# A change to a kernel

A Trainium2 kernel in raw Bass. Each change is traced through the code before it is run; then its result is given, and at the end why.

## The inputs

From the reference program:

~~~python
kernel_name = 'mk_gnn_ffn_d4_gnn_r16_9f5d5f'
~~~

The reference program's inputs, by name, type and shape:

~~~text
x: float32 [625, 768]
src: int32 [10000]
dst: int32 [10000]
edge_type_3: int32 [10000]
node_type_3: int32 [625]
L0_gnn_t: float32 []
L0_gnn_W1: float32 [768, 1536]
L0_gnn_b1: float32 [1536]
L0_gnn_bn_gamma: float32 [1536]
L0_gnn_bn_beta: float32 [1536]
L0_gnn_bn_mean: float32 [1536]
L0_gnn_bn_var: float32 [1536]
L0_gnn_W2: float32 [1536, 768]
L0_gnn_b2: float32 [768]
L0_ffn_gate_w: float32 [8, 768]
L0_ffn_w1: float32 [8, 768, 192]
L0_ffn_b1: float32 [8, 192]
L0_ffn_w2: float32 [8, 192, 768]
L0_ffn_b2: float32 [8, 768]
L1_gnn_W1: float32 [768, 768]
L1_gnn_b1: float32 [768]
L1_gnn_W2: float32 [768, 768]
L1_gnn_b2: float32 [768]
L1_ffn_router_w: float32 [8, 768]
L1_ffn_w1: float32 [8, 128, 768]
L1_ffn_w2: float32 [8, 768, 128]
L2_gnn_W1: float32 [1024, 768]
L2_gnn_att_src1: float32 [8, 128]
L2_gnn_att_dst1: float32 [8, 128]
L2_gnn_b1: float32 [1024]
L2_gnn_W2: float32 [768, 1024]
L2_gnn_att_src2: float32 [1, 768]
L2_gnn_att_dst2: float32 [1, 768]
L2_gnn_b2: float32 [768]
L2_ffn_slot_params: float32 [768, 8, 4]
L2_ffn_scale: float32 []
L2_ffn_W_down: float32 [8, 768, 96]
L2_ffn_b_down: float32 [8, 96]
L2_ffn_W_up: float32 [8, 96, 768]
L2_ffn_b_up: float32 [8, 768]
L3_gnn_node_emb: float32 [3, 128]
L3_gnn_w_rel1: float32 [3, 896, 896]
L3_gnn_w_root1: float32 [896, 896]
L3_gnn_b1: float32 [896]
L3_gnn_w_rel2: float32 [3, 896, 768]
L3_gnn_w_root2: float32 [896, 768]
L3_gnn_b2: float32 [768]
L3_gnn_w_rel3: float32 [3, 768, 768]
L3_gnn_w_root3: float32 [768, 768]
L3_gnn_b3: float32 [768]
L3_ffn_gate_w: float32 [8, 768]
L3_ffn_w1: float32 [8, 768, 192]
L3_ffn_b1: float32 [8, 192]
L3_ffn_w2: float32 [8, 192, 768]
L3_ffn_b2: float32 [8, 768]
~~~

## The kernel

This version passes the check below. Parts that the changes do not touch are left out, as marked.

~~~python
import numpy as np
import concourse.bass as bass
import concourse.mybir as mybir
from concourse.alu_op_type import AluOpType as ALU
from contextlib import ExitStack
f32, f32r = mybir.dt.float32, mybir.dt.float32r
bf16, i16, i32, u32 = mybir.dt.bfloat16, mybir.dt.int16, mybir.dt.int32, mybir.dt.uint32
ACT = mybir.ActivationFunctionType
AX = mybir.AxisListType
P = 128
NODES, D = 625, 768
NT, TN = 5, 125
NP = NODES + 1
CH = [(0, 314), (314, 312)]
KD = D // P
EDGES = 10000
ET = EDGES // TN
HALF = NP // 2
FRACTION = 2.0 ** -12
SPAN_TILES = (28, 28, 24)
SPANS = len(SPAN_TILES)
SPAN_FIRST = tuple(sum(SPAN_TILES[:i]) for i in range(SPANS))
OFFSET = 0.4375
# ... lines 24 to 29 stand in the diff
K1 = D1 // P
RELS = 3
# ... lines 32 to 41 left out
LN_EPS = 1e-5
# ... lines 43 to 45 left out
DOWN = {
# ... lines 47 to 51 left out
def down_units(key):
    k, _, chunks, per = DOWN[key]
# ... lines 54 to 60 left out
FIRST_UNIT, at = {}, 0
for kind, key in SEQ_A + SEQ_B + SEQ_C:
# ... lines 63 to 67 left out
COLS, at = {}, 0
# ... lines 69 to 78 left out
def plan_groups():
# ... lines 80 to 82 left out
    def add(label, idx, sem, value):
        where[label, idx] = len(groups)
        groups.append((sem, value))
        closing.append((label, idx))
    def turned_behind(label, sem, following, first=0, between=None):
# ... lines 88 to 91 left out
        for n in range(NT):
            add(label, NT + n, sem, first + NT + n + 1)
# ... lines 94 to 101 left out
    def several(label, n, sem, first=0, per=1):
        for i in range(n):
            add(label, i, sem, first + (i + 1) * per)
    def sweep(label, before_last=()):
        for i in range(SPANS * NT):
# ... lines 107 to 113 stand in the diff
        for j in range(jobs + lag):
            if j < jobs:
# ... lines 116 to 178 left out
    several("f2_combineT", 2, "f2_combineT_read")
    several("f2_tilde", 1, "f2_tilde_read")
    several("f2_hidden", 1, "f2_hidden_read")
# ... lines 182 to 194 stand in the diff
            several(f"{key}_agg{r}", 2 * k, f"{key}_low", 2 * k * r)
            if key == "g3c" and r == RELS - 1:
# ... lines 197 to 202 left out
def families():
    table = {}
    def family(kind, totals):
        base = 0
        for layer, total in totals:
            table[layer + "_" + kind] = (kind, base)
            base += total
    def each(layers, total):
        return [(s, total) for s in layers.split()]
# ... lines 212 to 214 left out
    for kind in ("aggregated", "centre"):
# ... lines 216 to 229 left out
    for kind, n in (("routed", 1), ("routerT_read", 2), ("shifted", 1), ("exp", 1), ("probs", 1), ("combine", 4),
                    ("cT_pad", 1), ("combineT", NT), ("cpad_clear", 1)):
        family(kind, each("f0 f1 f3", n))
    family("bias_full", [("g0", 16), ("f0", 64), ("g1", 16), ("g1b", 16), ("g2", 16), ("f2", 16), ("g3a", 16),
# ... lines 234 to 249 stand in the diff
        family(kind, [("g2p", HEADS * NT), ("g2q", NT)])
    family("asT_read", [("g2p", 8), ("g2q", 2)])
    for kind, n in (("uvT_read", 4), ("uv", 2), ("pads", 2)):
# ... lines 253 to 255 left out
def network(nc, x_in, edges_in, wa, wb, wc, cols_in, bias_in, rows_in, att_in, scalars_in, w_down_in,
            w_up_in, emb_in, types_in, out):
    ctx = ExitStack()
    with ctx:
        sems = {}
        def S(event):
            name = FAMILY.get(event, (event, 0))[0]
            if name not in sems:
                sems[name] = ctx.enter_context(nc.semaphore(name))
            return sems[name]
        def E(event, count):
            return S(event), count + FAMILY.get(event, (event, 0))[1]
# ... lines 268 to 271 left out
        def up32(n):
            return -(-n // 32) * 32
# ... lines 274 to 279 left out
        def at_(name, shape, dt, off):
            return nc.alloc_sbuf_tensor_at(name, shape, dt, offset=off)
# ... lines 282 to 284 left out
        XT = region(2 * up32(K1 * NP * 4) + 64)
        HT = region(2 * 12 * NP * 4)
        NM = region(2 * NT * D1 * 4)
        xt_lo_off = XT + up32(K1 * NP * 4)
# ... lines 289 to 291 left out
        nm_hi = at_("nm_hi", [TN, NT, D1], f32r, NM)
        nm_lo = at_("nm_lo", [TN, NT, D1], f32r, NM + NT * D1 * 4)
# ... lines 294 to 300 left out
        acc = at_("acc", [TN, NT, D1], f32, HT)
        rel = at_("rel", [TN, RELS, NT, NP], f32r, HT + 17920)
        OH = HT + 17920 + up32(RELS * NT * NP * 4)
        assert OH <= NM
        OSLOTS = 4
# ... lines 306 to 322 left out
        adj = new("adj", [TN, NT, NP], f32r)
# ... lines 324 to 327 left out
        bias = at_("bias", [P, D1], f32, bias_off)
        bias8 = at_("bias8", [P, D], f32, bias_off)
        TSLOTS = 6
        tmp_off = region(TSLOTS * CH[0][1] * 4)
        tmp = at_("tmp", [P, TSLOTS, CH[0][1]], f32, tmp_off)
        iota = new("iota", [TN, NP], i16)
# ... lines 334 to 351 left out
        edge = new("edge", [TN, 3, ET])
# ... lines 353 to 355 left out
        def sm(n):
            a = used_small[0]
            used_small[0] += n
            assert used_small[0] <= SMALL
            return small[:, a:a + n]
        stats, moments, rstd = sm(NT * 12), sm(NT * 2), sm(NT)
        t_col, slot_scale, tiny, rounder, unrounder = (sm(1) for _ in range(5))
# ... lines 363 to 366 left out
        logit8, prob8, hot8, top8, idx8f = (sm(NT * 8) for _ in range(5))
        sum8, run8 = sm(NT), sm(8)
        unfraction, t_eps, centre = sm(1), sm(1), sm(NT)
# ... lines 370 to 376 stand in the diff
        emb = at_("emb", [RELS, TYPE_DIM], f32, tmp_off + 3200)
        asT = at_("asT", [2, NP], f32, gat_small)
        uT = at_("uT", [HEADS, NP], f32, gat_small + up32(NP * 4))
# ... lines 380 to 404 left out
        slot_out = f2_new("slot_out", [SLOTS, D])
        col_peak, col_sum = f2_new("col_peak", [TN, NT]), f2_new("col_sum", [TN, NT])
# ... lines 407 to 422 stand in the diff
        banks = [ctx.enter_context(nc.psum_tensor(f"bank{b}", [P, 512], f32)) for b in range(8)]
# ... lines 424 to 429 stand in the diff
        def await_group(engine, label, i):
            engine.wait_ge(*E("group_closed", CLOSED[label, i] + 1))
        def f(ap):
            return ap.bitcast(f32)
# ... lines 434 to 446 left out
        def _(sp):
# ... lines 448 to 529 left out
        def _(act):
# ... lines 531 to 549 left out
            def normal_rows(s):
                for n in range(NT + TURN_LAG):
                    if n < NT:
                        act.wait_ge(*E(s + "_aggregated", n + 1))
                        act.activation(rstd[0:TN, n:n + 1], moments[0:TN, 2 * n + 1:2 * n + 2], ACT.Sqrt,
                                       bias=ln_eps[0:TN]).then_inc(S(s + "_std"), 1)
                        act.wait_ge(*E(s + "_centre", n + 1))
                        act.activation(rows_of[s][:, n], x[0:TN, n], ACT.Identity, bias=centre[0:TN, n:n + 1],
                                       scale=rstd[0:TN, n:n + 1]).then_inc(S(s + "_xn"), 1)
# ... lines 559 to 563 left out
            def nodes_high(full, width, src, high, before=0):
                for n in range(NT):
                    act.wait_ge(*E(full, before + n + 1))
                    act.activation(nm_hi[:, n, 0:width], src[:, n, 0:width], ACT.Copy).then_inc(S(high), 1)
# ... lines 568 to 573 left out
            def counts(label, target, span):
                for s in range(NT):
# ... lines 576 to 587 stand in the diff
                    act.wait_ge(*E(label + "_rounded", s + 1))
                    act.activation(target[:, s, 0:HALF], rounded[:, s], ACT.Identity, bias=unrounder[0:TN]
# ... lines 590 to 597 stand in the diff
                for j in range(jobs + TSLOTS - 1):
                    if j < jobs:
# ... lines 600 to 602 left out
                        if j >= TSLOTS:
                            act.wait_ge(*E(s + "_low", j - TSLOTS + 1))
# ... lines 605 to 789 left out
            act.dma_start(node_type_i[:], types_in.to_broadcast([RELS, NODES])).then_inc(S("types_loaded"), 16)
# ... lines 791 to 802 left out
            fill_bias("g3a_bias_full", 4, D1)
# ... lines 804 to 816 stand in the diff
                if key == "g3a":
# ... lines 818 to 827 left out
        def _(dve):
            done = [0]
            def link(ins):
                done[0] += 1
                ins.then_inc(S("dve_step"), 1)
                dve.wait_ge(*E("dve_step", done[0]))
            TT, TS, STT = dve.tensor_tensor, dve.tensor_scalar, dve.scalar_tensor_tensor
            def node_stats(n, c):
                return dve.bn_stats(stats[0:TN, 12 * n + 6 * c:12 * n + 6 * c + 6], x[0:TN, n, c * 384:(c + 1) * 384])
            def layer_norm(s, dst, measured=False, factor=None):
                if not measured:
                    for n in range(NT):
                        for c in range(2):
                            last = node_stats(n, c)
                    link(last)
                for n in range(NT):
                    last = dve.bn_aggr(moments[0:TN, 2 * n:2 * n + 2], stats[0:TN, 12 * n:12 * n + 12])
                link(last)
                TS(rstd[0:TN], moments[0:TN].rearrange("p (n k) -> p n k", k=2)[:, :, 1], LN_EPS, None, ALU.add
                   ).then_inc(S(s + "_var"), 1)
                dve.wait_ge(*E(s + "_std", 1))
                link(dve.reciprocal(rstd[0:TN], rstd[0:TN]))
                if factor is not None:
                    link(TT(rstd[0:TN], rstd[0:TN], factor[0:TN], ALU.mult))
                for n in range(NT):
                    TS(dst(n), x[0:TN, n], moments[0:TN, 2 * n:2 * n + 1], rstd[0:TN, n:n + 1], ALU.subtract, ALU.mult
                       ).then_inc(S(s + "_xn"), 1)
# ... lines 855 to 893 left out
            def clear_pad(name):
                dve.memset(f(xT_hi[:, :, NODES:NP]), 0.0).then_inc(S(name), 1)
                dve.memset(f(xT_lo[:, :, NODES:NP]), 0.0).then_inc(S(name), 1)
            def xT_low_half(label, k):
                clear_pad(label + "_pad")
                for i in range(2 * NT):
# ... lines 900 to 902 left out
                    TT(xT_lo[:, a:b, at], bank(label, i)[:, 0:(b - a) * TN].rearrange("p (k n) -> p k n", n=TN),
                       f(xT_hi[:, a:b, at]), ALU.subtract).then_inc(S(label + "_low"), 1)
            def nodes_low(width, src, high, low):
                for n in range(NT):
# ... lines 907 to 923 stand in the diff
                    TS(dst_hot[0:TN, k], iota[:, 0:HALF + 1], dst_place[:, t:t + 1], dst_adds[:, t:t + 1],
                       ALU.is_equal, ALU.mult).then_inc(S(label + "_hot"), 1)
                def settle(label, target, span):
                    for s in range(NT):
# ... lines 928 to 989 stand in the diff
                    ft, (c0, cn) = i // 2, CH[i % 2]
                    dve.wait_ge(*E(key + "_high", first + i + 1))
                    TT(xT_lo[:, ft, c0:c0 + cn], bank(label, i)[:, 0:cn], f(xT_hi[:, ft, c0:c0 + cn]), ALU.subtract
                       ).then_inc(S(key + "_low"), 1)
            def add_to_nodes(s, label, factor=None, between=None, tile=None):
# ... lines 995 to 1101 left out
            def clear_before(s, event, count):
                dve.wait_ge(*E(event, count))
                dve.memset(cpad[:], 0.0).then_inc(S(s + "_cpad_clear"), 1)
                dve.memset(f(cT[:, NODES:NP]), 0.0).then_inc(S(s + "_cT_pad"), 1)
                clear_pad(s + "_xT_pad")
            def expert_layer(s, tiles, tile=None):
# ... lines 1108 to 1114 left out
                    clear_pad("g2_xT_pad")
                add_to_nodes(s, s + "_down", tile=tile)
# ... lines 1117 to 1128 stand in the diff
            TS(sign, is_low, -2.0, 1.0, ALU.mult, ALU.add)
            def products(n):
                dve.wait_ge(*E("g0_exp", n + 1))
                STT(msg[:, n], msg[:, n], 1e-7, e_full[n % 2][:], ALU.add, ALU.mult).then_inc(S("g0_num_full"), 1)
                dve.wait_ge(*E("g0_exp_high", n + 1))
                TT(e_lo[:, n], e_full[n % 2][:], f(e_hi[:, n]), ALU.subtract).then_inc(S("g0_exp_low"), 1)
            def messages(span, q):
# ... lines 1136 to 1164 left out
                elif (span, q) == (2, 0):
# ... lines 1166 to 1168 left out
                    await_group(dve, "g0_maxB", 0)
                    STT(peak_all[0:TN, 1:2], bank("g0_maxB", 0)[0:TN, 0:1], -1.0, t_eps[0:TN], ALU.mult, ALU.add
# ... lines 1171 to 1177 stand in the diff
                TT(nm_lo[:, n, 0:D], msg[:, n], f(nm_hi[:, n, 0:D]), ALU.subtract).then_inc(S("g0_num_low"), 1)
            def columns():
                dve.wait_ge(*E("gates_high", 1))
                TT(gates[:, :, 1], cols[:, COLS["f0_gate"][0]:COLS["f3_gate"][1]].rearrange("p (k e) -> p k e", e=EXPERTS),
                   f(gates[:, :, 0]), ALU.subtract).then_inc(S("gates_split"), 1)
# ... lines 1183 to 1188 left out
            await_group(dve, "A", SPANS * NT - 1)
            dve.memset(f(xT_hi[:, :, NODES:NP]), 0.0).then_inc(S("g0_xT_pad"), 1)
# ... lines 1191 to 1193 left out
            for j in range(2 * KD + 1):
                if j < 2 * KD:
                    (c0, cn), ft = CH[j // KD], j % KD
                    at, T, R = slice(c0, c0 + cn), tmp[:, j % 2, 0:cn], tmp[:, 2 + j % 2, 0:cn]
# ... lines 1198 to 1453 left out
            TS(logitsT[:, 0:NODES], logitsT[:, 0:NODES], row_sum[:], None, ALU.mult).then_inc(S("f2_dispatchT"), 1)
            await_group(dve, "f2_dispatch", 0)
            dve.tensor_copy(dispatch[:].rearrange("p n s -> p (n s)"), bank("f2_dispatch", 0)[0:TN, 0:NT * SLOTS]
                            ).then_inc(S("f2_dispatch_read"), 1)
            for i, (a, b) in enumerate(((0, 4), (4, NT))):
# ... lines 1459 to 1482 stand in the diff
               ).then_inc(S("f2_hidden_read"), 1)
            for n in range(NT):
                await_group(dve, "g3_emb", n)
                dve.tensor_copy(acc[:, n, D:D1], bank("g3_emb", n)[0:TN, 0:TYPE_DIM]).then_inc(S("g3_emb_low"), 1)
            for c in range(2):
# ... lines 1488 to 1501 stand in the diff
                TS(inv, bank("g3_deg", r)[0:TN, 0:2 * NT].rearrange("p (n k) -> p n k", k=2)[:, :, 0], 1.0, None,
                   ALU.max).then_inc(S("g3_deg_read"), 1)
                dve.wait_ge(*E("g3_deg_read", r + 1))
# ... lines 1505 to 1511 stand in the diff
                    at = slice(n * TN, (n + 1) * TN)
                    dve.wait_ge(*E(key + "_hT_high", i + 1))
# ... lines 1514 to 1529 stand in the diff
                dve.wait_ge(*E(key + "_bias_full", 16))
                for i in range(2 * NT):
                    n, c = i % NT, i // NT
                    at = slice(c * width, (c + 1) * width)
# ... lines 1534 to 1539 stand in the diff
                    messages_low(key, f"{key}_agg{r}", k, 2 * k * r)
                    dve.wait_ge(*E(key + "_acc", 2 * NT * (r + 1)))
                    for i in range(2 * NT):
# ... lines 1543 to 1545 left out
                        STT(acc[:, n, at], bank(f"{key}_rel{r}", i)[0:TN, 0:width],
                            rel_inv[0:TN, r * NT + n:r * NT + n + 1], acc[:, n, at], ALU.mult, ALU.add
                            ).then_inc(S(key + "_acc"), 1)
                        if r == RELS - 1:
                            dve.wait_ge(*E(key + "_acc", 2 * NT * (r + 1) + i + 1))
                            if key != "g3c":
                                TS(acc[:, n, at], acc[:, n, at], 0.0, None, ALU.max
                                   ).then_inc(S({"g3a": "g3b", "g3b": "g3c"}[key] + "_nodes"), 1)
# ... lines 1554 to 1565 left out
        def _(pe):
            def open_bank(label, i):
                g = WHERE[label, i]
                if g >= 8:
                    pe.wait_ge(*E(*GROUPS[g - 8]))
                return banks[g % 8]
            closed = [0]
            def close(ins, label, i):
                assert CLOSED[label, i] == closed[0], (label, i)
                closed[0] += 1
                ins.then_inc(S("group_closed"), 1)
# ... lines 1577 to 1660 left out
            def of_rel(r):
                return lambda s, c0, cn: rel[:, r, s, c0:c0 + cn]
            def count_edges(label, before_last=None):
                def step(span, t, k, first=False, last_tile=False):
                    pe.wait_ge(*E(label + "_hot", t * 2 + (2 + 2 * SPAN_FIRST[span])))
                    rows = slice(0, TN + 1 if first else TN)
                    for s in range(NT):
                        if first:
                            open_bank(label, span * NT + s)
                        ins = pe.matmul(bank(label, span * NT + s)[0:TN, 0:HALF + 1],
                                        src_hot[rows, k, s * TN:(s + 1) * TN], dst_hot[rows, k],
                                        start=first, stop=last_tile)
                        if last_tile:
                            close(ins, label, span * NT + s)
                    if not last_tile:
                        ins.then_inc(S(label + "_hot_used"), 1)
                for span, tiles in enumerate(SPAN_TILES):
                    if span == SPANS - 1 and before_last:
                        before_last()
                    for t in range(OSLOTS):
                        step(span, t, t, first=t == 0)
                    with pe.Fori(1, tiles // OSLOTS - 1) as q:
                        for k in range(OSLOTS):
                            step(span, q * OSLOTS + k, k)
                    for k in range(OSLOTS):
                        step(span, tiles - OSLOTS + k, k, last_tile=k == OSLOTS - 1)
            def degrees(label, i, counts_of):
                dst = open_bank(label, i)
                for n in range(NT):
                    for s in range(NT):
                        last = pe.matmul(dst[0:TN, 2 * n:2 * n + 2], counts_of(s, n * TN, TN), ones_r[0:TN, 0:2],
                                         start=s == 0, stop=s == NT - 1)
                close(last, label, i)
# ... lines 1694 to 1970 left out
            for c in range(2):
                for n in range(NT):
# ... lines 1973 to 1993 stand in the diff
                        degrees("g3_deg", r, of_rel(r))
                    gather(f"{key}_agg{r}", k, of_rel(r), key + "_nodes", lambda j, s: s + 1 if j == 0 else 0)
                    first = 2 * k * r
                    down(key, f"{key}_rel{r}", xT_hi, xT_lo,
                         lambda t: pe.wait_ge(*E(key + "_low", first + 2 * t + 2)), feed=r + 1,
# ... lines 1999 to 2011 left out
def laid_out(i):
# ... lines 2013 to 2015 left out
    def tiles(v):
# ... lines 2017 to 2023 left out
    for key, n in feeds.items():
# ... lines 2025 to 2071 left out
~~~

## The check

Each version is built for the chip and then run in the instruction-level simulator with its race detector on. The run must end, and the outputs must be finite and agree with the reference within bounds. A version can fail by a data race, a semaphore race, a deadlock, NaN or inf, wrong values, a read of memory that it has not written, or a refusal by the build. The simulator fills memory that was never written with NaN and refuses most reads of bytes that still belong to an earlier tile.

## Change 1, to the kernel above

~~~diff
--- before.py
+++ after.py
@@ -24,6 +24,20 @@
 assert sum(SPAN_TILES) == ET and SPANS == 3 and SPAN_TILES[-1] // 4 > 5
 assert max(SPAN_TILES) * TN < 4096 and max(SPAN_TILES) * TN * FRACTION - OFFSET < 0.5
 ROUNDER = 1.5 * 2.0 ** 23
+R_SLOTS = 8
+R_WIDE = 456
+R_NARROW = NP - R_WIDE
+R_BANKS = ((0, 1, True), (0, 3, False), (1, 2, True), (2, 3, True), (3, 4, True), (3, 5, False), (4, 5, True))
+R_STAGGER = (0, 1, 3, 4, 6, 7, 9)
+R_ENDS = (20, 49)
+R_RANKS = len(R_BANKS)
+R_DRAINS = SPANS * R_RANKS
+def r_first(p, r):
+    return R_ENDS[p - 1] + R_STAGGER[r] + 1 if p else 0
+def r_last(p, r):
+    return R_ENDS[p] + R_STAGGER[r] if p < SPANS - 1 else ET - 1
+assert 3 * R_NARROW <= 512 and all((r_last(p, r) - r_first(p, r) + 1) * TN * FRACTION - OFFSET < 0.5
+                                   for p in range(SPANS) for r in range(R_RANKS))
 LASTS = (SPANS - 1) * 5
 TYPE_DIM = 128
 D1 = D + TYPE_DIM
@@ -107,7 +121,7 @@
             if i == LASTS:
                 for group in before_last:
                     add(*group)
-            add(label, i, label + "_counted", i + 1)
+            add(label, i, label + "_settled", i + 1)
     def ffn(f, tiles):
         several(f + "_routerT", 2, f + "_routerT_read")
         jobs, lag = 2 * tiles, EXPERT_LAG
@@ -182,13 +196,12 @@
     several("g3_emb", NT, "g3_emb_low")
     several("f2_up", 2, "f2_up_read")
     several("f2_down", 2 * NT, "f2_x")
-    for r in range(RELS - 1):
-        sweep(f"R{r}")
+    several("R", R_DRAINS, "R_taken")
     for key, k in (("g3a", K1), ("g3b", K1), ("g3c", KD)):
         several(key + "_hT", 2 * NT, key + "_hT_low")
+        several(key + "_root", 2 * NT, key + "_acc", 0)
         if key == "g3a":
             several("g3_deg", RELS - 1, "g3_deg_read")
-        several(key + "_root", 2 * NT, key + "_acc", 0)
         for r in range(RELS):
             if key == "g3a" and r == RELS - 1:
                 add("g3_deg", r, "g3_deg_read", r + 1)
@@ -234,16 +247,12 @@
                          ("g3b", 16), ("g3c", 16), ("f3", 64)])
     family("rows_clear", each("f0 f3", 1))
     family("rows_split", each("f0 f3", 3))
-    family("hot", each("A R0 R1", 2 * ET))
-    family("hot_used", each("A R0 R1", ET - SPANS))
-    for kind in ("rounded", "counted"):
-        family(kind, each("A R0 R1", SPANS * NT))
-    family("whole", each("A R0 R1", NT))
-    family("whole_added", each("A R0 R1", LASTS))
-    family("fraction_added", each("A R0 R1", LASTS))
-    family("counts_ready", each("A R0 R1", NT))
     family("nodes", each("g3b g3c", 2 * NT))
     family("acc", each("g3a g3b g3c", 2 * NT * FEEDS))
+    for kind, a, r in (("hot", 2 * ET, 2 * ET), ("hot_used", ET - SPANS, ET - SPANS), ("rounded", SPANS * NT, R_DRAINS),
+                       ("whole", NT, R_RANKS), ("settled", SPANS * NT, R_DRAINS), ("counts_ready", NT, R_RANKS),
+                       ("fraction", LASTS, R_RANKS)):
+        family(kind, [("A", a), ("R", r)])
     for kind, n in (("asB_read", 2), ("max_done", NT), ("uvB_read", 4), ("shift", NT), ("leaky", NT), ):
         family(kind, [("g2p", n * HEADS), ("g2q", n)])
     for kind in ("powers", "prob"):
@@ -370,7 +379,7 @@
         is_low, sign, ln_eps = sm(1), sm(1), sm(1)
         sel8 = sm(SLOTS)
         a_src, a_dst, a_src5, a_max = (sm(NT * 8) for _ in range(4))
-        no_edge, slot_sum = sm(NT), sm(KD * 4)
+        no_edge, slot_sum, unoffset = sm(NT), sm(KD * 4), sm(1)
         a_part = sm(NT * 4)
         rstd_1 = a_part[:, 0:NT]
         idx8 = new("idx8", [P, NT * 8], u32)
@@ -407,16 +416,21 @@
         row_peak, row_sum = f2_new("row_peak", [SLOTS, 1]), f2_new("row_sum", [SLOTS, 1])
         f2_junk = f2_new("f2_junk", [TN, D])
         node_type_i = at_("node_type_i", [RELS, NODES], i32, tmp_off)
-        types = at_("types", [TN, ET], f32, xt_lo_off + 6400)
-        src_plus = at_("src_plus", [TN, ET], f32, xt_lo_off + 6400 + 320)
-        rel_source = at_("rel_source", [TN, RELS - 1, ET], f32, xt_lo_off + 6400 + 640)
+        r_src = at_("r_src", [P, R_SLOTS, NODES], bf16, XT)
+        r_dst = at_("r_dst", [P, R_SLOTS, NP], bf16, XT + up32(R_SLOTS * NODES * 2))
+        r_fraction = at_("r_fraction", [TN, 2 + NT * NP], f32, HT + 17920 + NT * NP * 4 - 8)[:, 2:].rearrange(
+            "p (n k) -> p n k", n=NT)
+        r_value = at_("r_value", [TN, 2, ET], f32, xt_lo_off + up32(KD * NP * 4) + 1024)
+        r_zeros = at_("r_zeros", [P, 3 * R_NARROW], bf16, XT + up32(R_SLOTS * NODES * 2) + up32(R_SLOTS * NP * 2))
+        r_taken = at_("r_taken", [TN, R_RANKS, 512], f32, HT + 42976)
+        r_rounded = at_("r_rounded", [TN, 3, 512], f32, tmp_off)
+        assert 42976 + R_RANKS * 2048 <= 2 * 12 * NP * 4 and 3 * 2048 <= TSLOTS * CH[0][1] * 4
         rounded = at_("rounded", [TN, NT, HALF], f32, tmp_off)
         assert NT * HALF * 4 <= TSLOTS * CH[0][1] * 4
         parts_off = XT + up32(OSLOTS * (NODES + 2 * HALF) * 2) + 704
         fraction_parts = at_("fraction_parts", [TN, NT, HALF], f32, up32(parts_off))
         assert up32(parts_off) + NT * HALF * 4 <= xt_lo_off
-        fraction_sums = {"A": at_("fraction_sums_A", [TN, NT, HALF], f32, HT + 52224),
-                         "R": at_("fraction_sums_R", [TN, NT, HALF], f32, xt_lo_off)}
+        fraction_sums = at_("fraction_sums", [TN, NT, HALF], f32, HT + 52224)
         dst_place = at_("dst_place", [TN, ET], f32, XT + up32(OSLOTS * (NODES + 2 * HALF) * 2) + 64)
         dst_adds = at_("dst_adds", [TN, ET], f32, XT + up32(OSLOTS * (NODES + 2 * HALF) * 2) + 64 + 320)
         type_hot = at_("type_hot", [RELS, NODES], f32, tmp_off + 3712)
@@ -424,6 +438,14 @@
         block = ctx.enter_context(nc.Block())
         def bank(label, i):
             return banks[WHERE[label, i] % 8]
+        def r_view(buffer, d):
+            s0, s1, wide = R_BANKS[d % R_RANKS]
+            if wide:
+                return buffer[0:TN, 0:R_WIDE]
+            return buffer[0:TN, 0:(s1 - s0) * R_NARROW].rearrange("p (s n) -> p s n", n=R_NARROW)
+        def r_target(counts, d):
+            s0, s1, wide = R_BANKS[d % R_RANKS]
+            return counts[:, s0, 0:R_WIDE] if wide else counts[:, s0:s1, R_WIDE:NP]
         def col(name, i=None):
             a, b = COLS[name]
             return cols[:, a:b] if i is None else cols[:, a + i:a + i + 1]
@@ -576,12 +598,10 @@
                     i = span * NT + s
                     await_group(act, label, i)
                     if span == 1:
-                        act.wait_ge(*E(label + "_counted", s + 1))
+                        act.wait_ge(*E(label + "_settled", s + 1))
                         act.wait_ge(*E(label + "_whole", s + 1))
                     elif span > 1:
                         act.wait_ge(*E(label + "_whole_added", i - 2 * NT + 1))
-                    elif label == "R1":
-                        act.wait_ge(*E("R0_whole_added", LASTS - NT + s + 1))
                     act.activation(rounded[:, s], bank(label, i)[0:TN, 0:HALF], ACT.Identity,
                                    bias=rounder[0:TN]).then_inc(S(label + "_rounded"), 1)
                 for s in range(NT if span == 0 else 0):
@@ -590,8 +610,8 @@
                                    ).then_inc(S(label + "_whole"), 1)
             def second_half(label, target):
                 for s in range(NT):
-                    act.wait_ge(*E(label + "_fraction_added", LASTS - NT + s + 1))
-                    act.activation(target[:, s, HALF:NP], fraction_sums[label[0]][:, s], ACT.Identity,
+                    act.wait_ge(*E(label + "_fraction", LASTS - NT + s + 1))
+                    act.activation(target[:, s, HALF:NP], fraction_sums[:, s], ACT.Identity,
                                    bias=unfraction[0:TN], scale=-1 / FRACTION).then_inc(S(label + "_counts_ready"), 1)
             def hidden(s, tiles, func, scale_bias, full):
                 jobs = 2 * tiles
@@ -804,13 +824,41 @@
             root_of_variance("g3")
             act.wait_ge(*E("g3_emb_low", NT))
             nodes_high("g3_xn", D1, acc, "g3a_nodes_high")
-            for r in range(RELS - 1):
-                for span in range(SPANS):
-                    counts(f"R{r}", rel[:, r], span)
-                second_half(f"R{r}", rel[:, r])
+            def take(d):
+                await_group(act, "R", d)
+                if d >= R_RANKS:
+                    act.wait_ge(*E("R_settled", d - R_RANKS + 1))
+                act.activation(r_view(r_taken[:, d % R_RANKS], d), r_view(bank("R", d), d), ACT.Identity,
+                               bias=unoffset[0:TN]).then_inc(S("R_taken"), 1)
+            def round_taken(d):
+                act.wait_ge(*E("R_taken", d + 1))
+                if d >= 3:
+                    act.wait_ge(*E("R_settled", d - 2))
+                act.activation(r_view(r_rounded[:, d % 3], d), r_view(r_taken[:, d % R_RANKS], d), ACT.Identity,
+                               bias=rounder[0:TN]).then_inc(S("R_rounded"), 1)
+            for d in range(R_DRAINS - R_RANKS):
+                take(d)
+                round_taken(d)
+                if d < R_RANKS:
+                    act.wait_ge(*E("R_rounded", d + 1))
+                    act.activation(r_target(rel[:, 0], d), r_view(r_rounded[:, d % 3], d), ACT.Identity, bias=unrounder[0:TN]
+                                   ).then_inc(S("R_whole"), 1)
+            for d in range(R_DRAINS - R_RANKS, R_DRAINS):
+                take(d)
+            def last_counts():
+                for d in range(R_DRAINS - R_RANKS, R_DRAINS + 2):
+                    if d < R_DRAINS:
+                        round_taken(d)
+                    if d >= R_DRAINS - R_RANKS + 2:
+                        i = d - 2
+                        act.wait_ge(*E("R_fraction", i - R_RANKS + 1))
+                        act.activation(r_target(rel[:, 1], i), r_target(r_fraction, i), ACT.Identity, bias=unfraction[0:TN],
+                                       scale=-1 / FRACTION).then_inc(S("R_counts_ready"), 1)
             for key, k, full in (("g3a", K1, "g3_xn"), ("g3b", K1, "g3b_nodes"), ("g3c", KD, "g3c_nodes")):
                 xT_high(key + "_hT", k)
-                if key != "g3a":
+                if key == "g3a":
+                    last_counts()
+                else:
                     nodes_high(full, k * P, acc, key + "_nodes_high", NT)
                 for r in range(RELS):
                     messages_high(key, f"{key}_agg{r}", k)
@@ -907,17 +955,17 @@
                     dve.wait_ge(*E(high, n + 1))
                     TT(nm_lo[:, n, 0:width], src[:, n, 0:width], f(nm_hi[:, n, 0:width]), ALU.subtract
                        ).then_inc(S(low), 1)
-            def split_destinations(before):
+            def split_destinations():
                 link(TS(dst_adds[:], edge[:, 1], float(HALF), None, ALU.is_ge))
                 TS(dst_place[:], dst_adds[:], -float(HALF), None, ALU.mult).then_inc(S("dst_split"), 1)
-                dve.wait_ge(*E("dst_split", before + 1))
+                dve.wait_ge(*E("dst_split", 1))
                 TT(dst_place[:], dst_place[:], edge[:, 1], ALU.add).then_inc(S("dst_split"), 1)
                 TS(dst_adds[:], dst_adds[:], FRACTION - 1.0, 1.0, ALU.mult, ALU.add).then_inc(S("dst_split"), 1)
-                dve.wait_ge(*E("dst_split", before + 3))
+                dve.wait_ge(*E("dst_split", 3))
             def offset_row():
                 dve.memset(src_hot[96:P, 0], 1.0).then_inc(S("offset_row"), 1)
                 dve.memset(dst_hot[96:P, 0], -OFFSET).then_inc(S("offset_row"), 1)
-            def one_hots(sweeps, offsets, behind=None, during=None):
+            def one_hots(label, source, target, during):
                 def hot(label, source, t, k):
                     TS(src_hot[0:TN, k], iota[:, 0:NODES], source[:, t:t + 1], None, ALU.is_equal
                        ).then_inc(S(label + "_hot"), 1)
@@ -928,62 +976,45 @@
                         i = span * NT + s
                         dve.wait_ge(*E(label + "_rounded", i + 1))
                         if span > 1:
-                            dve.wait_ge(*E(label + "_fraction_added", i - 2 * NT + 1))
-                        elif span and label == "R1":
-                            dve.wait_ge(*E("R0_fraction_added", LASTS - NT + s + 1))
-                        elif label == "R1":
-                            dve.wait_ge(*E("R0_counts_ready", s + 1))
-                        dst = fraction_parts[:, s] if span else fraction_sums[label[0]][:, s]
+                            dve.wait_ge(*E(label + "_fraction", i - 2 * NT + 1))
+                        dst = fraction_parts[:, s] if span else fraction_sums[:, s]
                         STT(dst, rounded[:, s], -ROUNDER, bank(label, i)[0:TN, 0:HALF],
-                            ALU.add, ALU.subtract).then_inc(S(label + "_counted"), 1)
+                            ALU.add, ALU.subtract).then_inc(S(label + "_settled"), 1)
                 def add_parts(label, target, span, s):
                     i = span * NT + s
-                    dve.wait_ge(*E(label + "_counted", i + 1))
-                    total = fraction_sums[label[0]][:, s]
+                    dve.wait_ge(*E(label + "_settled", i + 1))
+                    total = fraction_sums[:, s]
                     if span > 1:
-                        dve.wait_ge(*E(label + "_fraction_added", i - 2 * NT + 1))
-                    TT(total, total, fraction_parts[:, s], ALU.add).then_inc(S(label + "_fraction_added"), 1)
+                        dve.wait_ge(*E(label + "_fraction", i - 2 * NT + 1))
+                    TT(total, total, fraction_parts[:, s], ALU.add).then_inc(S(label + "_fraction"), 1)
                     dve.wait_ge(*E(label + "_whole", s + 1))
                     if span > 1:
                         dve.wait_ge(*E(label + "_whole_added", i - 2 * NT + 1))
                     STT(target[:, s, 0:HALF], rounded[:, s], -ROUNDER, f(target[:, s, 0:HALF]), ALU.add, ALU.add
                         ).then_inc(S(label + "_whole_added"), 1)
-                dve.wait_ge(*E("offset_row", offsets))
-                spans = [(label, source, target, span) for label, source, target in sweeps for span in range(SPANS)]
-                for n, (label, source, target, span) in enumerate(spans):
-                    first, tiles = SPAN_FIRST[span], SPAN_TILES[span]
+                dve.wait_ge(*E("offset_row", 3))
+                for span, (first, tiles) in enumerate(zip(SPAN_FIRST, SPAN_TILES)):
                     for t in range(OSLOTS):
-                        if n:
-                            before, last = spans[n - 1][0], spans[n - 1][3]
+                        if span:
                             if t < OSLOTS - 1:
-                                dve.wait_ge(*E(before + "_hot_used", SPAN_FIRST[last] + SPAN_TILES[last] - last
-                                               - OSLOTS + t + 1))
+                                dve.wait_ge(*E(label + "_hot_used", first - span + 1 - OSLOTS + t + 1))
                             else:
-                                await_group(dve, before, last * NT + NT - 1)
+                                await_group(dve, label, span * NT - 1)
                         hot(label, source, first + t, t)
-                    if n:
-                        before, _, its_target, last = spans[n - 1]
-                        if during:
-                            during(span, 0)
-                        settle(before, its_target, last)
-                        if last == SPANS - 1:
-                            for s in range(NT):
-                                add_parts(before, its_target, last, s)
-                        if behind:
-                            behind(n)
+                    if span:
+                        during(span, 0)
+                        settle(label, target, span - 1)
                     for q in range(1, tiles // OSLOTS):
                         for k in range(OSLOTS):
                             dve.wait_ge(*E(label + "_hot_used", first - span + (q - 1) * OSLOTS + k + 1))
                             hot(label, source, first + q * OSLOTS + k, k)
                         if 1 < span and q <= NT:
                             add_parts(label, target, span - 1, q - 1)
-                        if during:
-                            during(span, q)
-                label, _, target, span = spans[-1]
-                settle(label, target, span)
+                        during(span, q)
+                settle(label, target, SPANS - 1)
                 for s in range(NT):
-                    add_parts(label, target, span, s)
-                dve.wait_ge(*E(label + "_fraction_added", LASTS))
+                    add_parts(label, target, SPANS - 1, s)
+                dve.wait_ge(*E(label + "_fraction", LASTS))
                 dve.wait_ge(*E(label + "_whole_added", LASTS))
             def messages_low(key, label, k, first=0):
                 for i in range(2 * k):
@@ -1117,12 +1148,13 @@
             dve.memset(ln_eps, LN_EPS)
             dve.memset(rounder, ROUNDER)
             dve.memset(unrounder, -ROUNDER)
+            dve.memset(unoffset, -OFFSET)
             dve.memset(unfraction, SPANS * OFFSET / FRACTION).then_inc(S("offset_row"), 1)
             offset_row()
             dve.memset(tiny, 1e-30)
             dve.wait_ge(*E("edges_loaded", 16))
             link(dve.tensor_copy(edge[:], e_int[0:TN]))
-            split_destinations(0)
+            split_destinations()
             dve.wait_ge(*E("consts", CONSTS))
             dve.tensor_copy(iota8, idx8[:, 0:8])
             dve.tensor_copy(rel_index, idx8[:, 8:9])
@@ -1171,7 +1203,7 @@
                         ).then_inc(S("g0_maxB_read"), 1)
                 elif span == 2 and q > 1:
                     products(q - 2)
-            one_hots([("A", edge[:, 0], adj)], 3, during=messages)
+            one_hots("A", edge[:, 0], adj, messages)
             products(NT - 1)
             for n in range(NT):
                 dve.wait_ge(*E("g0_num_high", n + 1))
@@ -1459,24 +1491,29 @@
                 await_group(dve, "f2_combineT", i)
                 dve.tensor_copy(combineT[:, a * TN:b * TN], bank("f2_combineT", i)[0:SLOTS, 0:(b - a) * TN]
                                 ).then_inc(S("f2_combineT_read"), 1)
+            TS(r_value[:, 0], edge[:, 2], 0.0, None, ALU.is_equal)
+            link(TS(r_value[:, 1], edge[:, 2], 1.0, FRACTION, ALU.is_equal, ALU.mult))
+            link(TT(r_value[:, 0], r_value[:, 0], r_value[:, 1], ALU.add))
+            def relation_hot(t):
+                k = t % R_SLOTS
+                if t >= R_SLOTS:
+                    used, ended = t - R_SLOTS, [r_last(p, R_RANKS - 1) for p in range(SPANS)]
+                    if used in ended:
+                        await_group(dve, "R", R_RANKS * ended.index(used) + R_RANKS - 1)
+                    else:
+                        dve.wait_ge(*E("R_hot_used", used + 1 - sum(e < used for e in ended)))
+                TS(r_src[0:TN, k], iota[:, 0:NODES], edge[:, 0, t:t + 1], None, ALU.is_equal).then_inc(S("R_hot"), 1)
+                TS(r_dst[0:TN, k], iota[:, 0:NP], edge[:, 1, t:t + 1], r_value[:, 0, t:t + 1], ALU.is_equal, ALU.mult
+                   ).then_inc(S("R_hot"), 1)
+            dve.memset(r_zeros[:], 0.0).then_inc(S("R_zeros"), 1)
+            for t in range(R_SLOTS):
+                relation_hot(t)
             await_group(dve, "f2_tilde", 0)
             dve.tensor_copy(tildeT[:].rearrange("p k s -> p (k s)"), bank("f2_tilde", 0)[:, 0:KD * SLOTS]
                             ).then_inc(S("f2_tilde_read"), 1)
             dve.memset(hidden_diag[:], 0.0).then_inc(S("f2_diag_clear"), 1)
             dve.wait_ge(*E("types_loaded", 16))
             TS(type_hot[:], node_type_i[:], rel_index[0:RELS], None, ALU.is_equal).then_inc(S("type_hot"), 1)
-            link(dve.tensor_copy(types[:], edge[:, 2]))
-            TS(src_plus[:], edge[:, 0], 1.0, None, ALU.add)
-            for r in range(RELS - 1):
-                last = TS(rel_source[:, r], types[:], float(r), None, ALU.is_equal)
-            link(last)
-            for r in range(RELS - 1):
-                last = TT(rel_source[:, r], rel_source[:, r], src_plus[:], ALU.mult)
-            link(last)
-            for r in range(RELS - 1):
-                last = TS(rel_source[:, r], rel_source[:, r], -1.0, None, ALU.add)
-            link(last)
-            split_destinations(3)
             await_group(dve, "f2_hidden", 0)
             TT(slot_hidden[:], bank("f2_hidden", 0)[0:SLOT_H, 0:SLOTS].rearrange("p (e s) -> p e s", s=4),
                col("b_down")[0:SLOT_H].unsqueeze(2).to_broadcast([SLOT_H, 8, 4]), ALU.add
@@ -1488,14 +1525,53 @@
                 await_group(dve, "f2_up", c)
                 dve.tensor_copy(slot_out[:, c * 384:(c + 1) * 384], bank("f2_up", c)[0:SLOTS, 0:384]
                                 ).then_inc(S("f2_up_read"), 1)
-            add_to_nodes("f2", "f2_down")
-            def low_nodes(n):
-                if n <= NT:
-                    dve.wait_ge(*E("g3a_nodes_high", n))
-                    TT(nm_lo[:, n - 1], acc[:, n - 1], f(nm_hi[:, n - 1]), ALU.subtract).then_inc(S("g3a_nodes_low"), 1)
-            offset_row()
-            layer_norm("g3", lambda n: acc[:, n, 0:D], True)
-            one_hots([(f"R{r}", rel_source[:, r], rel[:, r]) for r in range(RELS - 1)], 5, low_nodes)
+            for i in range(2 * NT):
+                n, at = i % NT, slice(i // NT * 384, (i // NT + 1) * 384)
+                await_group(dve, "f2_down", i)
+                TT(x[0:TN, n, at], bank("f2_down", i)[0:TN, 0:384], x[0:TN, n, at], ALU.add).then_inc(S("f2_x"), 1)
+            def settle_relations(d):
+                taken, rounded_ = r_view(r_taken[:, d % R_RANKS], d), r_view(r_rounded[:, d % 3], d)
+                whole, fraction = r_target(rel[:, 0], d), r_target(r_fraction, d)
+                dve.wait_ge(*E("R_rounded", d + 1))
+                if d < R_RANKS:
+                    STT(fraction, rounded_, -ROUNDER, taken, ALU.add, ALU.subtract).then_inc(S("R_settled"), 1)
+                    return
+                STT(taken, rounded_, -ROUNDER, taken, ALU.add, ALU.subtract).then_inc(S("R_parts"), 1)
+                dve.wait_ge(*E("R_parts", d - R_RANKS + 1))
+                dve.wait_ge(*E("R_settled", d - R_RANKS + 1))
+                ins = TT(fraction, fraction, taken, ALU.add)
+                if d >= 2 * R_RANKS:
+                    ins.then_inc(S("R_fraction"), 1)
+                else:
+                    dve.wait_ge(*E("R_whole", d - R_RANKS + 1))
+                STT(whole, rounded_, -ROUNDER, f(whole), ALU.add, ALU.add).then_inc(S("R_settled"), 1)
+            dve.wait_ge(*E("f2_x", 2 * NT))
+            for t in range(R_SLOTS, ET):
+                relation_hot(t)
+                i = t - R_SLOTS
+                if i < 2 * NT:
+                    last = node_stats(i // 2, i % 2)
+                elif i == 2 * NT:
+                    link(last)
+                    for n in range(NT):
+                        last = dve.bn_aggr(moments[0:TN, 2 * n:2 * n + 2], stats[0:TN, 12 * n:12 * n + 12])
+                elif i == 2 * NT + 1:
+                    link(last)
+                    TS(rstd[0:TN], moments[0:TN].rearrange("p (n k) -> p n k", k=2)[:, :, 1], LN_EPS, None, ALU.add
+                       ).then_inc(S("g3_var"), 1)
+                elif i == 2 * NT + 2:
+                    dve.wait_ge(*E("g3_std", 1))
+                    link(dve.reciprocal(rstd[0:TN], rstd[0:TN]))
+                for n in range(NT):
+                    if i == 2 * NT + 3 + n:
+                        TS(acc[:, n, 0:D], x[0:TN, n], moments[0:TN, 2 * n:2 * n + 1], rstd[0:TN, n:n + 1],
+                           ALU.subtract, ALU.mult).then_inc(S("g3_xn"), 1)
+                    if i == 2 * NT + 6 + n:
+                        dve.wait_ge(*E("g3a_nodes_high", n + 1))
+                        TT(nm_lo[:, n], acc[:, n], f(nm_hi[:, n]), ALU.subtract).then_inc(S("g3a_nodes_low"), 1)
+                for d in range(R_DRAINS - R_RANKS):
+                    if t == r_last(d // R_RANKS, d % R_RANKS) + R_SLOTS + 1:
+                        settle_relations(d)
             def degrees(r):
                 inv = rel_inv[0:TN, r * NT:(r + 1) * NT]
                 await_group(dve, "g3_deg", r)
@@ -1505,7 +1581,7 @@
                 link(dve.reciprocal(inv, inv))
             for key, k, width in (("g3a", K1, 448), ("g3b", K1, 384), ("g3c", KD, 384)):
                 if key == "g3a":
-                    dve.wait_ge(*E("R1_counts_ready", NT))
+                    await_group(dve, "R", R_DRAINS - 1)
                 clear_pad(key + "_hT_pad")
                 for i in range(2 * NT):
                     n, (a, b) = i // 2, ((0, 4), (4, k))[i % 2]
@@ -1514,16 +1590,8 @@
                     TT(xT_lo[:, a:b, at], bank(key + "_hT", i)[:, 0:(b - a) * TN].rearrange("p (k n) -> p k n", n=TN),
                        f(xT_hi[:, a:b, at]), ALU.subtract).then_inc(S(key + "_hT_low"), 1)
                 if key == "g3a":
-                    for r in range(RELS - 1):
-                        degrees(r)
-                    for s in range(NT):
-                        dve.wait_ge(*E("R0_whole_added", LASTS))
-                        dve.wait_ge(*E("R0_counts_ready", NT))
-                        TT(rel[:, 2, s], f(adj[:, s]), f(rel[:, 0, s]), ALU.subtract).then_inc(S("others"), 1)
-                    for s in range(NT):
-                        dve.wait_ge(*E("R1_counts_ready", s + 1))
-                        dve.wait_ge(*E("others", s + 1))
-                        TT(rel[:, 2, s], f(rel[:, 2, s]), f(rel[:, 1, s]), ALU.subtract).then_inc(S("last_relation"), 1)
+                    for d in range(R_DRAINS - R_RANKS, R_DRAINS):
+                        settle_relations(d)
                 else:
                     nodes_low(k * P, acc, key + "_nodes_high", key + "_nodes_low")
                 dve.wait_ge(*E(key + "_nodes_low", NT))
@@ -1534,6 +1602,18 @@
                     await_group(dve, key + "_root", i)
                     TT(acc[:, n, at], bank(key + "_root", i)[0:TN, 0:width], bias[0:TN, at], ALU.add
                        ).then_inc(S(key + "_acc"), 1)
+                    if key == "g3a" and i == NT - 1:
+                        dve.wait_ge(*E("R_settled", R_DRAINS))
+                        dve.wait_ge(*E("R_counts_ready", R_RANKS))
+                        for s in range(NT):
+                            TT(rel[:, 2, s], f(adj[:, s]), f(rel[:, 0, s]), ALU.subtract).then_inc(S("others"), 1)
+                        for s in range(NT):
+                            dve.wait_ge(*E("others", s + 1))
+                            TT(rel[:, 2, s], f(rel[:, 2, s]), f(rel[:, 1, s]), ALU.subtract
+                               ).then_inc(S("last_relation"), 1)
+                if key == "g3a":
+                    for r in range(RELS - 1):
+                        degrees(r)
                 for r in range(RELS):
                     if key == "g3a" and r == RELS - 1:
                         degrees(r)
@@ -1973,21 +2053,38 @@
                     dst = open_bank("f2_down", c * NT + n)
                     close(pe.matmul(dst[0:TN, 0:384], combineT[:, n * TN:(n + 1) * TN],
                                     slot_out[:, c * 384:(c + 1) * 384], start=True, stop=True), "f2_down", c * NT + n)
-            pe.wait_ge(*E("offset_row", 5))
-            for r in range(RELS - 1):
-                count_edges(f"R{r}")
+            pe.wait_ge(*E("R_zeros", 1))
+            for t in range(ET):
+                k = t % R_SLOTS
+                pe.wait_ge(*E("R_hot", 2 * t + 2))
+                for r, (s0, s1, wide) in enumerate(R_BANKS):
+                    p = next(p for p in range(SPANS) if t <= r_last(p, r))
+                    d, at, cn = R_RANKS * p + r, *((slice(0, R_WIDE), R_WIDE) if wide else (slice(R_WIDE, NP), R_NARROW))
+                    if t == r_first(p, r):
+                        open_bank("R", d)
+                        if not wide:
+                            pe.matmul(bank("R", d)[0:TN, 0:(s1 - s0) * cn], r_src[0:TN, k, 0:TN],
+                                      r_zeros[0:TN, 0:(s1 - s0) * cn], start=True, stop=False)
+                    for c, s in enumerate(range(s0, s1)):
+                        last = pe.matmul(bank("R", d)[0:TN, c * cn:(c + 1) * cn], r_src[0:TN, k, s * TN:(s + 1) * TN],
+                                         r_dst[0:TN, k, at], start=t == r_first(p, r) and wide,
+                                         stop=t == r_last(p, r) and s == s1 - 1)
+                    if t == r_last(p, r):
+                        close(last, "R", d)
+                    elif r == R_RANKS - 1:
+                        last.then_inc(S("R_hot_used"), 1)
             for key, k, ready in (("g3a", K1, "g3_xn"), ("g3b", K1, "g3b_nodes"), ("g3c", KD, "g3c_nodes")):
                 if key == "g3a":
                     pe.wait_ge(*E("g3_emb_low", NT))
                 transposes(key + "_hT", acc, k, ready, 0 if key == "g3a" else NT)
-                if key == "g3a":
-                    for r in range(RELS - 1):
-                        pe.wait_ge(*E(f"R{r}_whole_added", LASTS))
-                        pe.wait_ge(*E(f"R{r}_counts_ready", NT))
-                        degrees("g3_deg", r, of_rel(r))
                 pe.wait_ge(*E(key + "_hT_pad", 2))
                 down(key, key + "_root", xT_hi, xT_lo, lambda k: None,
                      tile_ready=lambda n: pe.wait_ge(*E(key + "_hT_low", 2 * n + 2)))
+                if key == "g3a":
+                    pe.wait_ge(*E("R_settled", R_DRAINS))
+                    pe.wait_ge(*E("R_counts_ready", R_RANKS))
+                    for r in range(RELS - 1):
+                        degrees("g3_deg", r, of_rel(r))
                 for r in range(RELS):
                     if key == "g3a" and r == RELS - 1:
                         pe.wait_ge(*E("last_relation", NT))
~~~

### Trace

**Step 1. Hunks in order.**
- Constants: 8 slots, widths 456 and 170, seven ranks, 21 drains, with staggered ends.
- Plan: `sweep` uses `_settled`. `R` is 21 groups released by `R_taken`. `g3_deg` moves behind the first `_root`.
- Families: `A` and `R` share hot, hot_used, rounded, whole, settled, counts_ready and fraction.
- SBUF: adds `unoffset`, `r_src`, `r_dst`, `r_zeros`, `r_value`, `r_fraction`, `r_taken` and `r_rounded`. `types`, `src_plus` and `rel_source` go.
- ACT: `take`, `round_taken` and `last_counts` replace the R0/R1 counts.
- DVE: `one_hots` serves A only. New are `relation_hot`, `settle_relations`, an inline f2 add and an inline g3 norm. The `others` block moves.
- PE: one pass over 80 tiles into seven banks. The degrees follow root.

**Step 2. Arithmetic.** `r_value` is 1 for type 0, 2^-12 for type 1 and 0 for type 2, all exact in bf16. Is the fraction always under half? Rank 6 in period 0 covers tiles 0..29: 3750/4096 - 0.4375 = 0.478. Period 2 rank 0 covers 50..79, again 30 tiles. Taken = W + F - 0.4375, and rounded - ROUNDER = W. The settled fraction is 0.4375 - F, and three of them sum to 1.3125 - F. `scale=-1 / FRACTION` with `unfraction` = 3·OFFSET/FRACTION returns the type 1 count. The bias `unoffset` replaces the offset row. The values are right.

**Step 3. Bank coverage and accumulation.** Wide ranks 0, 2, 3, 4, 6 hold source tiles 0..4, columns 0..455. Narrow ranks 1 and 5 hold tiles 0..2 and 3..4, with 510 and 340 columns. Could one narrow start clear a sibling's bits? Only the zero matmul has `start=True`, and it covers every narrow column. The later matmuls have `start` false because of `and wide`. By the Trainium skill's PSUM page they then accumulate where bits are set. Wide banks start on their single matmul. `stop` reaches only the last narrow slice. The PSUM page says it has no effect on hardware.

**Step 4. Close order.** Closing tiles are 20,21,23,24,26,27,29, then 49..58, then 79 for all seven in rank order. That is d order, which the assertion in `close` needs. At t=21, d=7 opens on the bank before d=0's, while d=1..6 run. At t=22, d=8 opens on d=0's bank and waits `R_taken` 1.

**Step 5. Is there a cycle through ACT?** ACT reaches `take(0)` only after `nodes_high`, which needs `g3_xn` 5, issued by DVE at i=17, t=25. `relation_hot(25)` needs tile 17 used, which PE has passed. `take(4)` lies behind `round_taken(3)`, needing `R_settled` 1. `settle_relations(0)` comes at t=29 and needs tile 21. PE halts at 28 for d=12 until `take(4)`, which is free by then. At 30, d=13 needs `take(5)`, behind settle(1) at t=30 (tile 22 used). Middle trip: d=14 opens at 50 and needs d=6 taken, behind settle(2) at t=32. settle(13) is at t=67, and `take(20)` needs it. The low-node work ends at t=28. No cycle forms.

**Step 6. Slot reuse.** Each tile increments `R_hot_used` except 29, 58 and 79, where rank 6 closes. The total is 77, matching `ET - SPANS`. For used=29 DVE awaits group 6. For used=30 it waits 31-1=30, which is tile 30's increment. Rank 6 is PE's last reader of the slot, and matmuls complete in order. Sound.

**Step 7. Semaphore totals.** R_hot is 160, R_rounded 21, R_settled 7+14=21, R_whole 7, R_fraction 7 and R_counts_ready 7. A_settled is 15 and A_fraction 10, both matching the bases. `offset_row` receives 3, and the wait is 3. `dst_split` waits 1 and 3 are literal and suit the single call.

**Step 8. Taken and rounded buffers.** Does a rewrite overtake a reader? `take(d)` waits `R_settled` d-6, given after the last use of d-7. `round_taken(d)` waits d-2, which is settle(d-3). ACT's own read by `R_whole` of job d-3 is issued before it. ACT also waits `R_rounded` d before then, through job d-1, an increment issued after that read. The in-place STT on `taken` is fenced by `R_parts`. For d in 7..13 the fraction TT has no increment, but the STT behind it increments `R_settled`, awaited at d+7. `R_whole` is awaited for d 7..13 and stays covered later.

**Step 9. Addresses.** `r_fraction` starts at HT+30432, a multiple of 32. Dropping two words gives HT+30440, exactly `rel[:, 1]`. The final ACT write is elementwise in place, after `R_fraction`. `r_taken` covers HT+42976..57312, over `rel[:, 2]` (from 42960). That relation is written only after `R_settled` 21 and `R_counts_ready` 7. `r_rounded` takes 6144 of 7536 bytes over `type_hot` and `emb`. ACT waits `g3_emb_low` before any R drain. What else sits at `OH` is left out.

**Step 10. XT overlay.** `r_src` ends at XT+10016, `r_dst` at 20032 and `r_zeros` at 21052, which is xt_lo+3516. `r_value` is xt_lo+16064..16704, inside 17536. Can g3 writes to xT hit live hots? DVE awaits group 20 before `clear_pad`, and ACT writes after a g3a_hT close, behind all R matmuls. The early side is less plain: slots 0..7 are written before `f2_tilde` is awaited. f2_dispatch has closed, so the earlier PE router reads are past. The placement of the `f2_new` tensors is left out, and no printed line shows a clash.

**Step 11. Inline norm.** `link(last)` at i=10 increments on node_stats of i=9, though hots were issued since. The wait still names that increment. Moments, variance, `g3_std` and reciprocal are each fenced. `node_stats` follows the wait `f2_x` 10. `unoffset` reaches ACT through DVE hots, PE and the group close.

**Step 12. Tail.** hT0 reuses d=13's bank and hT7 d=20's. All takes precede `xT_high`. In `last_counts`, round 17 waits settled 15, given by settle(14), which needs only round 14. DVE at root i=4 waits counts that ACT reaches without root. PE opens hT, root, deg as planned, and degrees wait both relation semaphores. Engine rules: bf16 matmul operands, ACT and PE on PSUM, DVE inputs starting at partition 0. These are legal.

**Step 13. Weighing.** No fault follows from the printed lines. The riskiest new access is the early write of `r_src`/`r_dst` over XT during f2. On the printed side `await_group(dve, "f2_dispatch", 0)` orders it, while the f2 layout remains unseen. Second is the reuse of `rel[:, 2]` as `r_taken`, closed by `dve.wait_ge(*E("R_settled", R_DRAINS))` with the counts wait. The forecast is a pass.

Verdict before the run: it passes the check (chance of passing: 76 in 100).

### Result

The version deadlocked.

~~~text
DeadlockException: Deadlock detected!
simulate(): machine quiescent with 43 timeline(s) still parked — deadlock:
  core 0 I-12792: parked on SemWait { wait: SyncWait { sync_type: semaphore, id: 196, ant_name: Some("acc"), wait_mode: sem_ge_imm, wait_value: Some(1), wait_reg: None }, receive_overhead_ns: 29 }
  core 0 I-12811: par
~~~

## Trying a fix

The message, cut at its second entry, shows a wait for `acc` to reach 1. That is likely PE opening `g3a_root` 8, whose bank is released by the first `g3a_acc`. DVE never gets there. In `last_counts` at d=16, i is 14, so `act.wait_ge(*E("R_fraction", i - R_RANKS + 1))` asks for 8, or 18 on the shared semaphore after A's total of 10. `settle_relations` increments `R_fraction` only for d=14..20, seven times in all. ACT parks before round 17, DVE parks in `settle_relations(17)` on `R_rounded` 18, and root 0 is never read. A repair of the wait can ask for 1..7 for i=14..20. Correcting the wait agrees with the seven increments and with the total `R_RANKS` in `families`. Incrementing earlier jobs would need both changed. The other printed `_fraction` waits count correctly.

~~~diff
--- before.py
+++ after.py
@@ -852,5 +852,5 @@
                     if d >= R_DRAINS - R_RANKS + 2:
                         i = d - 2
-                        act.wait_ge(*E("R_fraction", i - R_RANKS + 1))
+                        act.wait_ge(*E("R_fraction", i - 2 * R_RANKS + 1))
                         act.activation(r_target(rel[:, 1], i), r_target(r_fraction, i), ACT.Identity, bias=unfraction[0:TN],
                                        scale=-1 / FRACTION).then_inc(S("R_counts_ready"), 1)
~~~

Job 14 now waits for 1 and job 20 for 7, each given by the sum that the in-place ACT write reads. ACT then rounds 17 to 20, DVE finishes the settles and reads the root groups, and PE opens root 8. No count or space total changes. The remaining risk is what the deadlock hid: the rewrite of `rel[:, 2]`, the degrees behind root, and the left-out buffer layout. A pass is likely. Chance of passing: 85 in 100.

The patched version passed the check.

The run confirms that the one changed wait cures the deadlock, and no second fault showed; the patched version was not run on a chip. The patch gives up no part of the change. Another place to mend is `if d >= 2 * R_RANKS:`: with an increment from d=7 on, the old waits 8..14 would match. The wait for `R_whole` in the `else` branch could stay as it is for d=7..13, where the STT on `whole` reads what ACT wrote there. The cause says this "would need both changed", but `R` is last in its family, so by the printed lines its total sets no base.

## Why change 1 failed

The rule comes from the code's counts: a wait above the total of all increments never ends. Before the change, `add_parts` gave `_fraction_added` once per source tile in spans 1 and 2, ten times without a condition, and `second_half` asked for 6..10. A chip would hang too (not run); the Trainium skill's page on debugging hangs lists unsatisfiable semaphore waits as a cause.

The trace in hindsight. Step 12 went wrong. It read `last_counts` and checked only that `round_taken(17)` gets its `R_settled` 15, then asserted that "DVE at root i=4 waits counts that ACT reaches without root". The `R_fraction` wait between the rounds was never given a number. Step 7 had counted "R_fraction 7" and compared A's totals with the family bases, but it set the 7 beside no wait.

Step 9 closed the in-place final write with "after `R_fraction`", taking the wait as one that can be met. Step 5's "No cycle forms" holds for the span it walked, up to `take(20)`, and no step carried ACT and DVE through every wait of drains 14..20. Step 8 is right in its outcome but wrong in one reason. Its "ACT also waits `R_rounded` d before then, through job d-1" fails for d=8 and d=9, because `if d < R_RANKS:` gives jobs 7 and 8 no such wait. There the wait for `R_taken` d+1 in `round_taken(d)` names an ACT instruction issued after the read, and orders the rewrite.

Step 13 then ranked address overlays as the riskiest access and left this wait out; the patched version passed with those overlays as they stood.

To carry over. For each semaphore, and above all where an increment stands behind a condition such as `if d >= 2 * R_RANKS:`, compute the first and last value of every wait and compare them with the number of increments actually issued, not only with the family total.
